# Moving the block-inverse join one pipeline turn earlier, with the per-engine schedules rebalanced around it

A Trainium2 kernel in raw Bass, reviewed for correctness before it was run.

## The reference

~~~python
import numpy as np
import jax
import jax.numpy as jnp
def _softmax(x, axis=-1):
    return jax.nn.softmax(x, axis=axis)
def _gelu(x):
    return jax.nn.gelu(x, approximate=True)
def _silu(x):
    return jax.nn.silu(x)
def _sigmoid(x):
    return jax.nn.sigmoid(x)
def _layernorm(x, axis=-1, eps=1e-05):
    m = jnp.mean(x, axis=axis, keepdims=True)
    v = jnp.var(x, axis=axis, keepdims=True)
    return (x - m) / jnp.sqrt(v + eps)
def _scatter_add(tgt, idx, src, axis=0):
    return tgt.at[idx].add(src)
def _segment_sum(src, seg, n):
    return jax.ops.segment_sum(src, seg, n)
kernel_name = 'mk_sandwich_d1_jaxref_r8_f8dc60'
def setup_inputs(seed: int=0):
    np.random.seed(seed)
    _w = jnp.asarray
    def _L0_attn_setup():
        import jax, jax.numpy as jnp
        import numpy as np
        from jax import lax
        B, S, HID = (4, 256, 256)
        NH, DK, DV = (32, 64, 64)
        KDIM, VDIM = (NH * DK, NH * DV)
        CONV_DIM = 2 * KDIM + VDIM
        K_CONV = 4
        EPS = 1e-06
        def _l2norm(x):
            return x * lax.rsqrt(jnp.sum(x * x, -1, keepdims=True) + EPS)
        key = jax.random.key(seed)
        ks = jax.random.split(key, 8)
        return {'hidden_states': jax.random.normal(ks[0], (B, S, HID), jnp.float32), 'w_qkvz': jax.random.normal(ks[1], (2 * KDIM + 2 * VDIM, HID), jnp.float32) * 0.02, 'w_ba': jax.random.normal(ks[2], (2 * NH, HID), jnp.float32) * 0.02, 'conv_w': jax.random.normal(ks[3], (CONV_DIM, 1, K_CONV), jnp.float32) * 0.5, 'A_log': jnp.log(jax.random.uniform(ks[4], (NH,), jnp.float32, 0.1, 16.0)), 'dt_bias': jnp.ones((NH,), jnp.float32), 'norm_weight': jnp.ones((DV,), jnp.float32), 'w_out': jax.random.normal(ks[5], (HID, VDIM), jnp.float32) * 0.02}
    _L0_attn_in = _L0_attn_setup()
    def _L0_ffn_setup():
        import jax, jax.numpy as jnp
        import numpy as np
        HIDDEN = 256
        INTER = 1024
        BATCH, LOCAL_SEQ = (2, 512)
        key = jax.random.key(seed)
        k1, k2, k3 = jax.random.split(key, 3)
        h_shard = jax.random.normal(k1, (BATCH, LOCAL_SEQ, HIDDEN), dtype=jnp.float32)
        w_gate_up = jax.random.normal(k2, (2 * INTER, HIDDEN), dtype=jnp.float32) * 0.02
        w_down = jax.random.normal(k3, (HIDDEN, INTER), dtype=jnp.float32) * 0.02
        return {'h_shard': h_shard, 'w_gate_up': w_gate_up, 'w_down': w_down}
    _L0_ffn_in = _L0_ffn_setup()
    _d = {'L0_attn_hidden_states': _L0_attn_in['hidden_states'], 'L0_attn_w_qkvz': _L0_attn_in['w_qkvz'], 'L0_attn_w_ba': _L0_attn_in['w_ba'], 'L0_attn_conv_w': _L0_attn_in['conv_w'], 'L0_attn_A_log': _L0_attn_in['A_log'], 'L0_attn_dt_bias': _L0_attn_in['dt_bias'], 'L0_attn_norm_weight': _L0_attn_in['norm_weight'], 'L0_attn_w_out': _L0_attn_in['w_out'], 'L0_ffn_w_gate_up': _L0_ffn_in['w_gate_up'], 'L0_ffn_w_down': _L0_ffn_in['w_down']}
    _x0 = _d['L0_attn_hidden_states']
    _d['L0_attn_hidden_states'] = jax.random.normal(jax.random.fold_in(jax.random.key(seed), 1), (16, 256, 256), dtype=_x0.dtype)
    del _x0
    return _d
def reference(L0_attn_hidden_states, L0_attn_w_qkvz, L0_attn_w_ba, L0_attn_conv_w, L0_attn_A_log, L0_attn_dt_bias, L0_attn_norm_weight, L0_attn_w_out, L0_ffn_w_gate_up, L0_ffn_w_down):
    def _L0_attn_ref(hidden_states, w_qkvz, w_ba, conv_w, A_log, dt_bias, norm_weight, w_out):
        import jax, jax.numpy as jnp
        import numpy as np
        from jax import lax
        B, S, HID = (4, 256, 256)
        NH, DK, DV = (32, 64, 64)
        KDIM, VDIM = (NH * DK, NH * DV)
        CONV_DIM = 2 * KDIM + VDIM
        K_CONV = 4
        EPS = 1e-06
        def _l2norm(x):
            return x * lax.rsqrt(jnp.sum(x * x, -1, keepdims=True) + EPS)
        Bsz, Sl, _ = hidden_states.shape
        qkvz = (hidden_states @ w_qkvz.T).reshape(Bsz, Sl, NH, 2 * DK + 2 * DV)
        q, k, v, z = jnp.split(qkvz, [DK, 2 * DK, 2 * DK + DV], axis=-1)
        ba = (hidden_states @ w_ba.T).reshape(Bsz, Sl, NH, 2)
        b, a = (ba[..., 0], ba[..., 1])
        mixed = jnp.concatenate([q.reshape(Bsz, Sl, -1), k.reshape(Bsz, Sl, -1), v.reshape(Bsz, Sl, -1)], -1)
        mixed = jnp.swapaxes(mixed, 1, 2)
        mixed = lax.conv_general_dilated(mixed, conv_w, (1,), [(K_CONV - 1, 0)], dimension_numbers=('NCH', 'OIH', 'NCH'), feature_group_count=CONV_DIM)
        mixed = jnp.swapaxes(mixed, 1, 2)
        qf, kf, vf = jnp.split(mixed, [KDIM, 2 * KDIM], axis=-1)
        q = qf.reshape(Bsz, Sl, NH, DK)
        k = kf.reshape(Bsz, Sl, NH, DK)
        v = vf.reshape(Bsz, Sl, NH, DV)
        g = -jnp.exp(A_log) * jax.nn.softplus(a + dt_bias)
        beta = jax.nn.sigmoid(b)
        q = _l2norm(q) * DK ** (-0.5)
        k = _l2norm(k)
        qs = jnp.moveaxis(q, 1, 0)
        ks_ = jnp.moveaxis(k, 1, 0)
        vs = jnp.moveaxis(v, 1, 0)
        gs = jnp.moveaxis(g, 1, 0)
        bs = jnp.moveaxis(beta, 1, 0)
        def step(Sstate, xs):
            q_t, k_t, v_t, g_t, b_t = xs
            Sstate = Sstate * jnp.exp(g_t)[..., None, None]
            kv = jnp.einsum('bhk,bhkv->bhv', k_t, Sstate)
            delta = (v_t - kv) * b_t[..., None]
            Sstate = Sstate + k_t[..., :, None] * delta[..., None, :]
            o_t = jnp.einsum('bhk,bhkv->bhv', q_t, Sstate)
            return (Sstate, o_t)
        S0 = jnp.zeros((Bsz, NH, DK, DV), q.dtype)
        _, o = lax.scan(step, S0, (qs, ks_, vs, gs, bs))
        o = jnp.moveaxis(o, 0, 1)
        var = jnp.mean(o * o, -1, keepdims=True)
        o = o * lax.rsqrt(var + EPS) * norm_weight * jax.nn.sigmoid(z)
        return o.reshape(Bsz, Sl, VDIM) @ w_out.T
    def _L0_ffn_ref(h_shard, w_gate_up, w_down):
        import jax, jax.numpy as jnp
        import numpy as np
        HIDDEN = 256
        INTER = 1024
        BATCH, LOCAL_SEQ = (2, 512)
        batch, local_seq, hidden = h_shard.shape
        gate_up = jnp.einsum('bsh,oh->bso', h_shard, w_gate_up)
        gate, up = jnp.split(gate_up, 2, axis=-1)
        h = jax.nn.silu(gate) * up
        out = jnp.einsum('bsi,hi->bsh', h, w_down)
        return out
    x = L0_attn_hidden_states
    x = x + _layernorm(_L0_attn_ref(_layernorm(x, axis=-1), L0_attn_w_qkvz, L0_attn_w_ba, L0_attn_conv_w, L0_attn_A_log, L0_attn_dt_bias, L0_attn_norm_weight, L0_attn_w_out), axis=-1)
    x = x + _layernorm(_L0_ffn_ref(_layernorm(x, axis=-1), L0_ffn_w_gate_up, L0_ffn_w_down), axis=-1)
    return x
_drawn_inputs = setup_inputs
def setup_inputs(seed=0):
    import zlib
    import numpy as np
    out = dict(_drawn_inputs(seed))
    spreads = {'L0_attn_dt_bias': (1.0, 0.6), 'L0_attn_norm_weight': (1.0, 0.2)}
    factors = {}
    for name, (base, spread) in spreads.items():
        noise = np.random.default_rng([zlib.crc32(name.encode()), seed]).standard_normal(out[name].shape)
        drawn = base * np.exp(spread * noise) if base else spread * noise
        out[name] = jnp.asarray(drawn.astype(out[name].dtype))
    for name, factor in factors.items():
        out[name] = (out[name] * factor).astype(out[name].dtype)
    return out
~~~

## The kernel before

This version passed the check below.

Parts that the change does not touch are left out, as marked.

~~~python
from contextlib import ExitStack
import concourse.bass as bass
from concourse import mybir
def gated_delta_sandwich(nc, x, w_qkvz, w_ba, conv_w, a_log, dt_bias, norm_w, w_out, w_gu, w_dn,
                         c_ident, c_masks, c_ones, c_eye, out):
    F32 = mybir.dt.float32
    ALU = mybir.AluOpType
    ACT = mybir.ActivationFunctionType
    AX = mybir.AxisListType
    P = 128
    HID = 256
    HT = HID // P
    TOK = x.shape[0]
    SEQ = 256
    TB = 512
    NSP = TOK // TB
    TT = TB // P
    NHG = 8
    D = 64
    C = 64
    NCH = SEQ // C
    PAIRS = 2
    G = PAIRS * TB // C
    GP = G // PAIRS
    PS = G // NCH
    STEPS = NHG * NSP
    B = 32
    UNITS = 2 * 2 * G
    TAPS = 4
    NH = 32
    INTER = 1024
    IT = INTER // P
    EPS_LN = 1e-5
    EPS_QK = 1e-6
    BIG = 1e18
    ctx = ExitStack()
    with ctx:
        def sb(name, shape):
            return ctx.enter_context(nc.sbuf_tensor(name, shape, F32))
        def sem(name):
            return ctx.enter_context(nc.semaphore(name))
        def scratch(name, shape):
            return nc.dram_tensor(name, shape, F32, kind="Internal").ap()
# ... lines 44 to 95 left out
        banks = [ctx.enter_context(nc.psum_tensor(f"bank{i}", [P, 512], F32)) for i in range(8)]
# ... lines 97 to 122 left out
        with ExitStack() as s1:
            def sb1(name, shape):
                return s1.enter_context(nc.sbuf_tensor(name, shape, F32))
            def sem1(name):
                return s1.enter_context(nc.semaphore(name))
# ... lines 128 to 152 left out
            CONSTS = 16 * 8
# ... lines 154 to 323 left out
        with ExitStack() as s2:
            def sems(names):
                return (s2.enter_context(nc.semaphore(n)) for n in names.split())
            xw_in, cw_in, wo_in, gc_in, k_wide_in, v_wide_in, kt_wide_in, a_un_in, z_in, a_d_out, zx_d_out = sems(
                "xw_in cw_in wo_in gc_in k_wide_in v_wide_in kt_wide_in a_un_in z_in a_d_out zx_d_out")
            XW, CW, GCB, WIDE, AUN, ZIN, ADO, ZXO = 32, 16, 64, 32, 32, 96, 64, 32
# ... lines 330 to 340 left out
            VTAPS = 2 * (TAPS - 1)
# ... lines 342 to 347 left out
            with nc.Block() as block:
                @block.sync
                def _(sync):
# ... lines 351 to 359 left out
                    def load_wo(e):
                        wait(sp, op_full, e.at(2, -2))
                        sp.dma_start(wo[e.par][:, :, :].rearrange("p a h -> p (a h)"), w_out[e.index() // NSP]) \
                            .then_inc(wo_in, 16)
# ... lines 364 to 390 left out
                    def units(m):
                        wait(sp, mats_done, m.at(4, 4))
                        for h in range(2):
                            for k in range(2):
# ... lines 395 to 404 left out
                    def scatter_z(n):
# ... lines 406 to 409 left out
                        wait(sp, zr_full, n.at(4))
                        wait(sp, zoff_full, n.at(2))
                        sp.wait_ge(zx_d_out, n.at(ZXO, ZXO))
                        for h in range(2):
                            for k in range(2):
                                u, r = (2 * h + k) * G, D * h + B * k
                                sp.dma_start(z_wide[r:r + B, :, r:r + B],
                                             z_d[u:u + G].rearrange("g i j -> i g j")).then_inc(z_in, 16)
                        for h in range(2):
                            u = 2 * h * G
                            sp.dma_start(x_top[D * h:D * h + B, :, :],
                                         x_d[u:u + G].rearrange("g i j -> i g j")).then_inc(z_in, 16)
                    def turn(n, e, m, load=True):
                        if e:
# ... lines 424 to 451 left out
                def _(pool):
                    own = Own(pool, pool_self)
                    def differences(m):
                        pool.wait_ge(gc_in, m.at(GCB, GCB))
                        wait(pool, mats_done, m.at(4))
                        nc.gpsimd.tensor_tensor(dec_a[:, :, :], gcrow[:, :, :], col(gccol[:, :]).broadcast_to([P, G, C]),
                                                ALU.subtract).then_inc(diff_done, 1)
# ... lines 459 to 467 left out
                    def conv_v(m):
                        for a in range(PAIRS):
                            pool.wait_ge(tap_done, m.at(6, 5 + a))
                            for d in range(1, TAPS):
# ... lines 472 to 477 left out
                                nc.gpsimd.tensor_tensor(t[:, :, d:SEQ], t[:, :, d:SEQ], prod[:, :, 0:SEQ - d], ALU.add) \
                                    .then_inc(v_added, 1)
                    def clamp(m):
                        for a in range(PAIRS):
                            pool.wait_ge(z_exp, m.at(2, a + 1))
                            pool.sem_inc(pool_gate, 1)
                            nc.gpsimd.tensor_scalar(z_tmp[:, a, :], z_tmp[:, a, :], BIG, 0.0, ALU.min, ALU.max) \
                                .then_inc(z_clamped, 1)
                    def scale_q(m):
                        pool.wait_ge(egrow_done, m.at(1, 1))
                        wait(pool, o_full, m.at(1, -1))
                        wait(pool, state_done, m.at(3, -3))
                        pool.sem_inc(pool_gate, 1)
                        nc.gpsimd.tensor_copy(e_end[m.par][:, :], gcrow[:, :, C - 1])
                        for a in range(PAIRS):
                            pool.wait_ge(conv_done, m.at(4, 3 + a))
                            nc.gpsimd.tensor_tensor(
                                q_g[m.par][:, a * GP:(a + 1) * GP, :],
                                kq[m.par][:, 1, a, :].rearrange("p (g c) -> p g c", c=C),
                                gcrow[:, a * GP:(a + 1) * GP, :], ALU.mult).then_inc(qg_done, 1)
                    def scale_decays(m):
                        pool.wait_ge(cols_done, m.at(1, 1))
# ... lines 500 to 515 left out
                            nc.gpsimd.tensor_tensor(gate[:, a, :], gate[:, a, :], l_z[n.par][:, a, :], ALU.add) \
                                .then_inc(comb_done, 1)
                    def turn(n, e, m):
                        if n:
                            square_q(n)
                        if m:
                            differences(m)
                            conv_v(m)
                            mask(m)
                            clamp(m)
                        if n:
                            combine(n)
                        if m:
                            scale_q(m)
                            scale_decays(m)
                            double(m)
                        own.turn()
                    turn(None, None, Step(None, 0))
                    turn(None, Step(None, 0), Step(None, 1))
                    turn(Step(None, 0), Step(None, 1), Step(None, 2))
                    turn(Step(None, 1), Step(None, 2), Step(None, 3))
                    with pool.Fori(1, STEPS // 2 - 1) as i:
                        turn(Step(i, 0), Step(i, 1), Step(i, 2))
                        turn(Step(i, 1), Step(i, 2), Step(i, 3))
                    turn(Step(None, STEPS - 2), Step(None, STEPS - 1), None)
                    turn(Step(None, STEPS - 1), None, None)
                @block.scalar
                def _(act):
                    own = Own(act, act_self)
                    def decays(m):
                        act.wait_ge(diff_done, m.at(1, 1))
                        k = own.mark(nc.scalar.activation(dec_p[:, :, :], dec_a[:, :, :], ACT.Abs))
# ... lines 548 to 552 left out
                        nc.scalar.activation(gcrow[:, :, :], gcrow[:, :, :], ACT.Exp).then_inc(egrow_done, 1)
                    def tile_out(m, s):
                        act.wait_ge(proj_full, m.at(8, s + 1))
                        if s >= 6:
# ... lines 557 to 581 left out
                    def scale_wo(e):
                        act.wait_ge(wo_in, e.at(16, 16))
                        nc.scalar.activation(wo[e.par][:, :, :], wo[e.par][:, :, :], ACT.Identity, scale=nw[:, 0:1]) \
                            .then_inc(wo_done, 1)
                    def squares(m):
                        act.wait_ge(v_added, m.at(VTAPS, VTAPS))
                        for a in range(PAIRS):
                            act.wait_ge(ktok_full, m.at(2, a + 1))
                            nc.scalar.activation(k_tok[:, a * GP:(a + 1) * GP, :],
                                                 banks[2 + a][:, :].rearrange("p (g c) -> p g c", c=C), ACT.Square) \
                                .then_inc(ksq_done, 1)
# ... lines 593 to 596 left out
                            nc.scalar.activation(l_z[m.par][:, a, :], z_tmp[:, a, :], ACT.Ln, bias=1.0).then_inc(z_log, 1)
                    def norms(m):
                        act.wait_ge(sumk_done, m.at(2, 2))
                        k = own.mark(nc.scalar.activation(lnk, sumk, ACT.Ln, bias=EPS_QK))
                        own.need(k)
                        nc.scalar.activation(r_k, lnk, ACT.Exp, scale=-0.5).then_inc(rk_done, 1)
                    def turn_inverse(e):
                        act.wait_ge(inv_done, e.at(1, 1))
                        nc.scalar.copy(t_un[:, :, :], x_un[:, :, :].rearrange("u i j -> u j i")).then_inc(zt_done, 1)
                    def join_inner(n):
                        wait(act, op_full, n.at(2))
                        for a in range(PAIRS):
                            act.wait_ge(p1_full, n.at(2, a + 1))
                            nc.scalar.copy(p1[:, a * GP:(a + 1) * GP, :],
                                           banks[2 + a][:, 0:GP * B].rearrange("p (g c) -> p g c", c=B)) \
                                .then_inc(p1_done, 1)
                    def join_outer(n):
                        for a in range(PAIRS):
                            act.wait_ge(zoff_full, n.at(2, a + 1))
                            for h in range(2):
                                r = D * h
                                ins = nc.scalar.mul(z_wide[r:r + B, a * GP:(a + 1) * GP, r + B:r + 2 * B],
                                                    banks[2 + a][r:r + B, 0:GP * B].rearrange("p (g c) -> p g c", c=B), -1.0)
                            ins.then_inc(zoff_done, 1)
                    def delta_out(n, c):
                        act.wait_ge(zr_full, n.at(4, c + 1))
                        nc.scalar.copy(delta[:, :, :], banks[4][:, 256:512].rearrange("p (a j) -> p a j", j=C)) \
                            .then_inc(delta_done, 1)
                    def square_o(n):
                        act.wait_ge(o_full, n.at(1, 1))
                        wait(act, op_full, n.at(2))
                        for a in range(PAIRS):
                            nc.scalar.activation(u_sq[:, a, :], banks[6 + a][:, :], ACT.Square).then_inc(usq_done, 1)
# ... lines 630 to 633 left out
                        for a in range(PAIRS):
                            act.wait_ge(ss_full, n.at(2, a + 1))
                            nc.scalar.activation(gate[:, a, :], banks[a][:, :], ACT.Ln, bias=D * EPS_QK * EPS_QK) \
                                .then_inc(var_log, 1)
                    def gates(n):
                        for a in range(PAIRS):
                            act.wait_ge(comb_done, n.at(2, a + 1))
                            nc.scalar.activation(gate[:, a, :], gate[:, a, :], ACT.Exp, scale=-0.5).then_inc(gate_done, 1)
                    def turn(n, e, m):
                        if m:
                            tile_out(m, 0)
                        if n:
                            join_inner(n)
                        if m:
                            tile_out(m, 1)
                        if n:
                            join_outer(n)
                            delta_out(n, 0)
                        if m:
                            tile_out(m, 2)
                            tile_out(m, 3)
                        if n:
                            delta_out(n, 1)
                        if m:
                            tile_out(m, 4)
                            v_taps(m, 0)
                            tile_out(m, 5)
                        if n:
                            delta_out(n, 2)
                        if m:
                            decays(m)
                            v_taps(m, 1)
                            tile_out(m, 6)
                            tile_out(m, 7)
                        if n:
                            delta_out(n, 3)
                            square_o(n)
                        if e:
                            scale_wo(e)
                        if m:
                            squares(m)
                        if n:
                            log_var(n, m)
                        if m:
                            norms(m)
                        if n:
                            gates(n)
                        if m:
                            log_z(m)
                        if e:
                            turn_inverse(e)
                        own.turn()
                    turn(None, None, Step(None, 0))
                    turn(None, Step(None, 0), Step(None, 1))
                    turn(Step(None, 0), Step(None, 1), Step(None, 2))
                    turn(Step(None, 1), Step(None, 2), Step(None, 3))
                    with act.Fori(1, STEPS // 2 - 1) as i:
                        turn(Step(i, 0), Step(i, 1), Step(i, 2))
                        turn(Step(i, 1), Step(i, 2), Step(i, 3))
                    turn(Step(None, STEPS - 2), Step(None, STEPS - 1), None)
                    turn(Step(None, STEPS - 1), None, None)
                @block.vector
                def _(dve):
# ... lines 697 to 701 left out
                    def conv_tap(m, s, d):
                        t = kq[m.par][:, s // 2, s % 2, :].rearrange("p (s t) -> p s t", t=SEQ)
                        src = banks[s % 2][:, :].rearrange("p (s t) -> p s t", t=SEQ)
                        if d == 1:
                            dve.wait_ge(tap_done, m.at(6, s + 1))
                        else:
                            own.need(last_tap[0])
                        w = s * TAPS + TAPS - 1 - d
                        ins = nc.vector.scalar_tensor_tensor(t[:, :, d:SEQ], src[:, :, 0:SEQ - d], cw[:, w:w + 1],
                                                             t[:, :, d:SEQ], ALU.mult, ALU.add)
                        if d == TAPS - 1:
                            ins.then_inc(conv_done, 1)
                        else:
                            last_tap[0] = own.mark(ins)
                    def eliminate(j, after):
# ... lines 717 to 731 left out
                    last_sub = [0]
                    def between(m, taps, e, columns):
                        ahead = max(len(taps) - len(columns), 0)
                        for i in range(max(len(taps), len(columns))):
# ... lines 736 to 758 left out
                    def scale_v(m):
                        wait(dve, zr_full, m.at(4, -4))
                        for a in range(PAIRS):
# ... lines 762 to 765 left out
                            nc.vector.tensor_tensor(v_r[m.par][:, g, :], banks[2 + a][:, :].rearrange("p (g c) -> p g c", c=C),
                                                    col(br[:, g]).broadcast_to([P, GP, C]), ALU.mult).then_inc(vr_done, 1)
                    cols_mark = [0]
                    def columns(m):
# ... lines 770 to 776 left out
                    def matrices(m, s):
# ... lines 778 to 780 left out
                        if s == 0:
                            dve.wait_ge(deca_done, m.at(1, 1))
                            dve.wait_ge(decp_done, m.at(1, 1))
                            wait(dve, p1_full, m.at(2, -2))
                            wait(dve, a_d_out, m.at(ADO, -ADO))
                            wait(dve, o_full, m.at(1, -1))
                        nc.vector.tensor_tensor(a_mat[m.par][:, g, :], src[:, :, 0, :], dec_a[:, g, :], ALU.mult)
                        nc.vector.tensor_tensor(p_t[m.par][:, g, :], src[:, :, 1, :], dec_p[:, g, :], ALU.mult) \
                            .then_inc(mats_done, 1)
                    decayed = [0]
                    four = [P, PS, C]
                    def residual(n, c):
                        dve.wait_ge(ks_full, n.at(3, c))
                        k = own.mark(nc.vector.tensor_tensor(
                            rhs[:, :, :], banks[4][:, 0:256].rearrange("p (a j) -> p a j", j=C),
                            col(b_eg[n.par][:, c:G:NCH]).broadcast_to(four), ALU.mult))
                        own.need(k)
                        nc.vector.tensor_tensor(rhs[:, :, :], grp(v_r[n.par], c), rhs[:, :, :], ALU.subtract) \
                            .then_inc(rhs_done, 1)
                    def decay_state(n, c):
                        if c == 1:
                            dve.wait_ge(qg_done, n.at(2, 2))
                        decayed[0] = own.mark(nc.vector.tensor_tensor(
                            s_dec[:, :, :], state[c % 2][:, :, :],
                            col(e_end[n.par][:, c:G:NCH]).broadcast_to(four), ALU.mult))
                    def new_state(n, c):
                        new = state[(c + 1) % 2]
                        psum = banks[5][:, 0:256].rearrange("p (a j) -> p a j", j=C)
                        dve.wait_ge(st_full, n.at(3, c + 1))
                        if c:
                            own.need(decayed[0])
                            nc.vector.tensor_tensor(new[:, :, :], psum, s_dec[:, :, :], ALU.add).then_inc(state_done, 1)
                        else:
                            nc.vector.tensor_copy(new[:, :, :], psum).then_inc(state_done, 1)
                    decayed = [0]
                    def gated(n):
                        for a in range(PAIRS):
                            dve.wait_ge(gate_done, n.at(2, a + 1))
                            nc.vector.tensor_tensor(u_sq[:, a, :], banks[6 + a][:, :], gate[:, a, :], ALU.mult) \
                                .then_inc(og_done, 1)
                    def accumulate(n, k):
                        dve.wait_ge(op_full, n.at(2, k + 1))
                        t0 = (n.index() % NSP) * TT + 2 * k
                        part = acc[:, bass.ds(t0, 2), :] if n.reg is not None else acc[:, t0:t0 + 2, :]
                        nc.vector.tensor_tensor(part, part, banks[k][:, :].rearrange("p (t h) -> p t h", h=HID), ALU.add) \
                            .then_inc(acc_done, 1)
                    TAPS_D = [range(6), range(8, 12), range(0), range(0)]
                    COLS_D = [range(0), range(4), range(7, 14), range(17, 24)]
                    TAPS_KS = [range(6, 8), range(0), range(0), range(0)]
                    COLS_KS = [range(0), range(4, 7), range(14, 17), range(0)]
                    COLS_LAST = [range(24, 26), range(26, B - 1)]
                    def turn(n, e, m):
                        for c in range(NCH):
                            if n and c:
                                residual(n, c)
                                if c < NCH - 1:
                                    decay_state(n, c)
                            between(m, TAPS_D[c], e, COLS_D[c])
                            if n and c < NCH - 1:
                                new_state(n, c)
                            if m and c == 0:
                                tail(m)
                            between(m, TAPS_KS[c], e, COLS_KS[c])
                        if m:
                            sum_k(m)
                            scale_k(m)
                        between(None, range(0), e, COLS_LAST[0])
                        if m:
                            columns(m)
                        if n:
                            gated(n)
                        if m:
                            scale_v(m)
                        between(None, range(0), e, COLS_LAST[1])
                        for s in range(NCH):
                            if n and s < 2:
                                accumulate(n, s)
                            if m:
                                matrices(m, s)
                        own.turn()
                    turn(None, None, Step(None, 0))
                    turn(None, Step(None, 0), Step(None, 1))
                    turn(Step(None, 0), Step(None, 1), Step(None, 2))
# ... lines 864 to 868 left out
                    turn(Step(None, STEPS - 1), None, None)
                @block.tensor
                def _(pe):
                    def gate_small():
                        pe.sem_inc(pe_gate2, 1)
                    def project(m, s):
                        if s == 0:
                            pe.wait_ge(xw_in, m.at(XW, XW))
                        if s >= 6:
                            pe.wait_ge(v_prod, m.at(VTAPS, (TAPS - 1) * (s - 5)))
                        elif s >= 2:
                            pe.wait_ge(conv_done, m.at(4, s - 1))
                        else:
                            wait(pe, acc_done, m.at(2, s - 5))
                        for h in range(HT):
                            ins = nc.tensor.matmul(banks[s % 2][:, :], w_sb[:, h, s * P:(s + 1) * P], xT[:, h, :],
                                                   start=(h == 0), stop=(h == HT - 1))
                        ins.then_inc(proj_full, 1)
                    def k_tokens(m, n):
                        pe.wait_ge(k_wide_in, m.at(WIDE, WIDE))
                        for a in range(PAIRS):
                            if n:
                                pe.wait_ge(zoff_done, n.at(2, a + 1))
                            else:
                                wait(pe, mats_done, m.at(4, a - 1))
                            for i in range(GP):
                                ins = nc.tensor.matmul(banks[2 + a][:, i * C:(i + 1) * C], k_wide[m.par][:, a * GP + i, :],
                                                       eye64, start=True, stop=True)
                            ins.then_inc(ktok_full, 1)
                    def v_tokens(m):
                        pe.wait_ge(v_wide_in, m.at(WIDE, WIDE))
                        for a in range(PAIRS):
                            pe.wait_ge(kt_done, m.at(2, a + 1))
                            for i in range(GP):
                                ins = nc.tensor.matmul(banks[2 + a][:, i * C:(i + 1) * C], v_wide[:, a * GP + i, :],
                                                       eye64, start=True, stop=True)
                            ins.then_inc(vtok_full, 1)
                    def scores(m, s):
                        if s < 2:
                            pe.wait_ge(vr_done, m.at(2, s + 1))
                        else:
                            pe.wait_ge(mats_done, m.at(4, s - 1))
                        for i in range(NCH):
                            t0 = (s % 2) * SEQ + i * C
                            ins = nc.tensor.matmul(banks[2 + s % 2][:, i * P:(i + 1) * P],
                                                   k_wide[m.par][:, s * NCH + i, :], kq[m.par][:, :, s // 2, t0:t0 + C],
                                                   start=True, stop=True)
                        ins.then_inc(score_full, 1)
                    def join_inner(n, e):
                        pe.wait_ge(z_in, n.at(ZIN, ZIN))
                        gate_small()
                        for a in range(PAIRS):
                            if e:
                                pe.wait_ge(mats_done, e.at(4, 3 + a))
                            else:
                                pe.wait_ge(zoff_done, n.at(2, a - 1))
                            gate_small()
                            for i in range(GP):
                                for h in range(2):
                                    top, low = slice(D * h, D * h + B), slice(D * h + B, D * h + D)
                                    ins = nc.tensor.matmul(banks[2 + a][top, i * B:(i + 1) * B],
                                                           a_mat[n.par][low, a * GP + i, 0:B], z_wide[low, a * GP + i, low],
                                                           start=True, stop=True)
                            ins.then_inc(p1_full, 1)
                    def join_outer(n):
                        for a in range(PAIRS):
                            pe.wait_ge(p1_done, n.at(2, a + 1))
                            gate_small()
                            for i in range(GP):
                                for h in range(2):
                                    top = slice(D * h, D * h + B)
                                    ins = nc.tensor.matmul(banks[2 + a][top, i * B:(i + 1) * B],
                                                           x_top[top, a * GP + i, :], p1[top, a * GP + i, :],
                                                           start=True, stop=True)
                            ins.then_inc(zoff_full, 1)
                    def key_state(n, c):
                        pe.wait_ge(state_done, n.at(3, c))
                        for i in range(PS):
                            ins = nc.tensor.matmul(banks[4][:, i * C:(i + 1) * C], k_wide[n.par][:, i * NCH + c, :],
                                                   state[c % 2][:, i, :], start=True, stop=True)
                        ins.then_inc(ks_full, 1)
                    def solve(n, c):
                        if c:
                            pe.wait_ge(rhs_done, n.at(3, c))
                        else:
                            pe.wait_ge(zoff_done, n.at(2, 2))
                        for i in range(PS):
                            g = i * NCH + c
                            ins = nc.tensor.matmul(banks[4][:, 256 + i * C:256 + (i + 1) * C], z_wide[:, g, :],
                                                   rhs[:, i, :] if c else v_r[n.par][:, g, :], start=True, stop=True)
                        ins.then_inc(zr_full, 1)
                    def advance(n, c):
                        if c == 0:
                            pe.wait_ge(kt_wide_in, n.at(WIDE, WIDE))
                            wait(pe, og_done, n.at(2))
                            pe.wait_ge(qg_done, n.at(2, 2))
                        pe.wait_ge(delta_done, n.at(4, c + 1))
                        if c < NCH - 1:
                            for i in range(PS):
                                g = i * NCH + c
                                ins = nc.tensor.matmul(banks[5][:, i * C:(i + 1) * C], kt_wide[n.par][:, g, :],
                                                       delta[:, i, :], start=True, stop=True)
                            ins.then_inc(st_full, 1)
                        else:
                            gate_small()
                        for i in range(PS):
                            g = i * NCH + c
                            col0 = (i % 2) * SEQ + c * C
                            for h in range(2):
                                half = slice(D * h, D * h + D)
                                o = banks[6 + i // 2][half, col0:col0 + C]
                                if c:
                                    nc.tensor.matmul(o, state[c % 2][half, i, :], q_g[n.par][half, g, :],
                                                     start=True, stop=False)
                                ins = nc.tensor.matmul(o, delta[half, i, :], p_t[n.par][half, g, :],
                                                       start=(c == 0), stop=True)
                        if c == NCH - 1:
                            ins.then_inc(o_full, 1)
                    def sum_squares(n, m):
                        pe.wait_ge(qsq_done, n.at(1, 1))
                        for a in range(PAIRS):
                            pe.wait_ge(usq_done, n.at(2, a + 1))
                            if m:
                                pe.wait_ge(z_exp, m.at(2, a + 1))
                            else:
                                pe.wait_ge(acc_done, n.at(2, a - 1))
                            nc.tensor.matmul(banks[a][:, :], ones[:, 0, :], u_sq[:, a, :], start=True, stop=False)
                            nc.tensor.matmul(banks[a][:, :], ones[:, 1, :], q_sq[:, a, :], start=False, stop=True) \
                                .then_inc(ss_full, 1)
                    def project_out(n):
                        pe.wait_ge(og_done, n.at(2, 2))
                        pe.wait_ge(wo_done, n.at(1, 1))
                        for k in range(2):
                            pe.wait_ge(var_log, n.at(2, k + 1))
                            for t in range(2):
                                for a in range(PAIRS):
                                    ins = nc.tensor.matmul(banks[k][:, t * HID:(t + 1) * HID],
                                                           u_sq[:, a, (2 * k + t) * P:(2 * k + t + 1) * P],
                                                           wo[n.par][:, a, :], start=(a == 0), stop=(a == PAIRS - 1))
                            ins.then_inc(op_full, 1)
                    def turn(n, e, m):
                        if m:
                            project(m, 0)
                        if n:
                            join_inner(n, e)
                        if m:
                            project(m, 1)
                        if n:
                            join_outer(n)
                        for c in range(NCH):
                            if n and c:
                                key_state(n, c)
                            if m and c:
                                project(m, 2 * c + 1)
                            if n:
                                solve(n, c)
                            if m and c < NCH - 1:
                                project(m, 2 * c + 2)
                            if n:
                                advance(n, c)
                        if m:
                            k_tokens(m, n)
                        if n:
                            sum_squares(n, m)
                        if m:
                            v_tokens(m)
                        if n:
                            project_out(n)
                        if m:
                            for s in range(NCH):
                                scores(m, s)
                    turn(None, None, Step(None, 0))
                    turn(None, Step(None, 0), Step(None, 1))
                    turn(Step(None, 0), Step(None, 1), Step(None, 2))
                    turn(Step(None, 1), Step(None, 2), Step(None, 3))
                    with pe.Fori(1, STEPS // 2 - 1) as i:
                        turn(Step(i, 0), Step(i, 1), Step(i, 2))
                        turn(Step(i, 1), Step(i, 2), Step(i, 3))
                    turn(Step(None, STEPS - 2), Step(None, STEPS - 1), None)
                    turn(Step(None, STEPS - 1), None, None)
        with ExitStack() as s3:
            def sems3(names):
                return (s3.enter_context(nc.semaphore(n)) for n in names.split())
# ... lines 1052 to 1057 left out
            at = dec_p[:, :, :].rearrange("p g c -> p (g c)").rearrange("p (t h) -> p t h", h=HID)
            x1 = a_mat[0][:, :, :].rearrange("p g c -> p (g c)").rearrange("p (t h) -> p t h", h=HID)
            yo = k_tok[:, :, :].rearrange("p g c -> p (g c)").rearrange("p (t h) -> p t h", h=HID)
            xs = q_sq
            sg = gate
            gs = u_sq
            hT = flat(v_wide)[:, 0:0 + 2048].rearrange("p (i t) -> p i t", t=TB)
            hT2 = flat(z_wide)[:, 0:2048].rearrange("p (i t) -> p i t", t=TB)
            stats = rhs[:, 0, 0:24].rearrange("p (t s) -> p t s", s=6)
            mv = rhs[:, 1, 0:8].rearrange("p (t s) -> p t s", s=2)
            rstd = rhs[:, 2, 0:4]
            def inner(i):
                return (hT if i < IT // 2 else hT2)[:, i % (IT // 2), :]
            wf_in, xr_in, y_out = sems3("wf_in xr_in y_out")
            var_ready, var_ln, rstd_ready, xn_ready, xT_ready, xT_copied = sems3(
# ... lines 1073 to 1075 left out
            NORMS = 3
            with nc.Block() as block:
# ... lines 1078 to 1104 left out
                def _(act):
                    def block_of_tokens(i):
# ... lines 1107 to 1117 left out
                        for k in range(IT):
                            s = sg[:, k % 2, :]
                            act.wait_ge(gu_full, i * IT + k + 1)
                            act.wait_ge(h_done, i * IT + k - 1) if k >= 2 else wait(act, h_done, i * IT)
                            nc.scalar.activation(s, banks[2 + 2 * (k % 2)][:, :], ACT.Exp, scale=-1.0).then_inc(g_exp, 1)
                            act.wait_ge(g_clamped, i * IT + k + 1)
# ... lines 1124 to 1213 left out
def kernel(L0_attn_hidden_states, L0_attn_w_qkvz, L0_attn_w_ba, L0_attn_conv_w, L0_attn_A_log, L0_attn_dt_bias,
# ... lines 1215 to 1244 left out
    for name, a in named.items():
        a = np.ascontiguousarray(a)
        arrays[f"in_{name}"] = a
        aps.append(nc.dram_tensor(f"in_{name}", a.shape, mb.dt.from_np(a.dtype), kind="ExternalInput").ap())
    aps.append(nc.dram_tensor("out_y", (batch * seq, hid), mb.dt.float32, kind="ExternalOutput").ap())
# ... lines 1250 to 1253 left out
~~~

## The change

The kernel runs a three-deep software pipeline: `m` projects, `e` inverts, `n` scans. The change moves the join of the 32×32 inverse blocks from the start of the scan turn to the end of the inversion turn, so a step can solve as soon as its turn opens. The join's PSUM moves from banks 2 and 3 to banks 4 and 5, which the scan of the previous step has finished with by then. VectorE's elimination columns and taps, ScalarE's order and GpSimd's clamp are rearranged so that the inverse is ready earlier.

~~~diff
--- before.py
+++ after.py
@@ -521,14 +521,14 @@
                         if m:
                             differences(m)
                             conv_v(m)
                             mask(m)
-                            clamp(m)
+                            scale_q(m)
                         if n:
                             combine(n)
                         if m:
-                            scale_q(m)
                             scale_decays(m)
+                            clamp(m)
                             double(m)
                         own.turn()
                     turn(None, None, Step(None, 0))
                     turn(None, Step(None, 0), Step(None, 1))
@@ -602,22 +602,22 @@
                         nc.scalar.activation(r_k, lnk, ACT.Exp, scale=-0.5).then_inc(rk_done, 1)
                     def turn_inverse(e):
                         act.wait_ge(inv_done, e.at(1, 1))
                         nc.scalar.copy(t_un[:, :, :], x_un[:, :, :].rearrange("u i j -> u j i")).then_inc(zt_done, 1)
-                    def join_inner(n):
-                        wait(act, op_full, n.at(2))
-                        for a in range(PAIRS):
-                            act.wait_ge(p1_full, n.at(2, a + 1))
+                    def join_inner(e):
+                        wait(act, op_full, e.at(2))
+                        for a in range(PAIRS):
+                            act.wait_ge(p1_full, e.at(2, a + 1))
                             nc.scalar.copy(p1[:, a * GP:(a + 1) * GP, :],
-                                           banks[2 + a][:, 0:GP * B].rearrange("p (g c) -> p g c", c=B)) \
+                                           banks[4 + a][:, 0:GP * B].rearrange("p (g c) -> p g c", c=B)) \
                                 .then_inc(p1_done, 1)
-                    def join_outer(n):
-                        for a in range(PAIRS):
-                            act.wait_ge(zoff_full, n.at(2, a + 1))
+                    def join_outer(e):
+                        for a in range(PAIRS):
+                            act.wait_ge(zoff_full, e.at(2, a + 1))
                             for h in range(2):
                                 r = D * h
                                 ins = nc.scalar.mul(z_wide[r:r + B, a * GP:(a + 1) * GP, r + B:r + 2 * B],
-                                                    banks[2 + a][r:r + B, 0:GP * B].rearrange("p (g c) -> p g c", c=B), -1.0)
+                                                    banks[4 + a][r:r + B, 0:GP * B].rearrange("p (g c) -> p g c", c=B), -1.0)
                             ins.then_inc(zoff_done, 1)
                     def delta_out(n, c):
                         act.wait_ge(zr_full, n.at(4, c + 1))
                         nc.scalar.copy(delta[:, :, :], banks[4][:, 256:512].rearrange("p (a j) -> p a j", j=C)) \
@@ -639,40 +639,37 @@
                         for a in range(PAIRS):
                             act.wait_ge(comb_done, n.at(2, a + 1))
                             nc.scalar.activation(gate[:, a, :], gate[:, a, :], ACT.Exp, scale=-0.5).then_inc(gate_done, 1)
                     def turn(n, e, m):
-                        if m:
-                            tile_out(m, 0)
                         if n:
-                            join_inner(n)
-                        if m:
-                            tile_out(m, 1)
-                        if n:
-                            join_outer(n)
                             delta_out(n, 0)
                         if m:
-                            tile_out(m, 2)
-                            tile_out(m, 3)
+                            for s in range(3):
+                                tile_out(m, s)
                         if n:
                             delta_out(n, 1)
                         if m:
+                            tile_out(m, 3)
+                            decays(m)
                             tile_out(m, 4)
                             v_taps(m, 0)
-                            tile_out(m, 5)
                         if n:
                             delta_out(n, 2)
                         if m:
-                            decays(m)
+                            tile_out(m, 5)
                             v_taps(m, 1)
                             tile_out(m, 6)
+                        if n:
+                            delta_out(n, 3)
+                        if m:
                             tile_out(m, 7)
                         if n:
-                            delta_out(n, 3)
                             square_o(n)
+                        if m:
+                            squares(m)
                         if e:
                             scale_wo(e)
-                        if m:
-                            squares(m)
+                            turn_inverse(e)
                         if n:
                             log_var(n, m)
                         if m:
                             norms(m)
@@ -680,9 +677,10 @@
                             gates(n)
                         if m:
                             log_z(m)
                         if e:
-                            turn_inverse(e)
+                            join_inner(e)
+                            join_outer(e)
                         own.turn()
                     turn(None, None, Step(None, 0))
                     turn(None, Step(None, 0), Step(None, 1))
                     turn(Step(None, 0), Step(None, 1), Step(None, 2))
@@ -823,13 +821,12 @@
                         t0 = (n.index() % NSP) * TT + 2 * k
                         part = acc[:, bass.ds(t0, 2), :] if n.reg is not None else acc[:, t0:t0 + 2, :]
                         nc.vector.tensor_tensor(part, part, banks[k][:, :].rearrange("p (t h) -> p t h", h=HID), ALU.add) \
                             .then_inc(acc_done, 1)
-                    TAPS_D = [range(6), range(8, 12), range(0), range(0)]
-                    COLS_D = [range(0), range(4), range(7, 14), range(17, 24)]
-                    TAPS_KS = [range(6, 8), range(0), range(0), range(0)]
-                    COLS_KS = [range(0), range(4, 7), range(14, 17), range(0)]
-                    COLS_LAST = [range(24, 26), range(26, B - 1)]
+                    TAPS_D = [range(3), range(6, 9), range(9, 12), range(0)]
+                    COLS_D = [range(0), range(6), range(8, 14), range(17, B - 1)]
+                    TAPS_KS = [range(3, 6), range(0), range(0), range(0)]
+                    COLS_KS = [range(0), range(6, 8), range(14, 17), range(0)]
                     def turn(n, e, m):
                         for c in range(NCH):
                             if n and c:
                                 residual(n, c)
@@ -843,16 +840,14 @@
                             between(m, TAPS_KS[c], e, COLS_KS[c])
                         if m:
                             sum_k(m)
                             scale_k(m)
-                        between(None, range(0), e, COLS_LAST[0])
                         if m:
                             columns(m)
                         if n:
                             gated(n)
                         if m:
                             scale_v(m)
-                        between(None, range(0), e, COLS_LAST[1])
                         for s in range(NCH):
                             if n and s < 2:
                                 accumulate(n, s)
                             if m:
@@ -883,15 +878,12 @@
                         for h in range(HT):
                             ins = nc.tensor.matmul(banks[s % 2][:, :], w_sb[:, h, s * P:(s + 1) * P], xT[:, h, :],
                                                    start=(h == 0), stop=(h == HT - 1))
                         ins.then_inc(proj_full, 1)
-                    def k_tokens(m, n):
+                    def k_tokens(m):
                         pe.wait_ge(k_wide_in, m.at(WIDE, WIDE))
                         for a in range(PAIRS):
-                            if n:
-                                pe.wait_ge(zoff_done, n.at(2, a + 1))
-                            else:
-                                wait(pe, mats_done, m.at(4, a - 1))
+                            wait(pe, mats_done, m.at(4, a - 1))
                             for i in range(GP):
                                 ins = nc.tensor.matmul(banks[2 + a][:, i * C:(i + 1) * C], k_wide[m.par][:, a * GP + i, :],
                                                        eye64, start=True, stop=True)
                             ins.then_inc(ktok_full, 1)
@@ -913,32 +905,29 @@
                             ins = nc.tensor.matmul(banks[2 + s % 2][:, i * P:(i + 1) * P],
                                                    k_wide[m.par][:, s * NCH + i, :], kq[m.par][:, :, s // 2, t0:t0 + C],
                                                    start=True, stop=True)
                         ins.then_inc(score_full, 1)
-                    def join_inner(n, e):
-                        pe.wait_ge(z_in, n.at(ZIN, ZIN))
+                    def join_inner(e):
+                        pe.wait_ge(z_in, e.at(ZIN, ZIN))
+                        wait(pe, delta_done, e.at(4))
+                        wait(pe, state_done, e.at(3))
                         gate_small()
                         for a in range(PAIRS):
-                            if e:
-                                pe.wait_ge(mats_done, e.at(4, 3 + a))
-                            else:
-                                pe.wait_ge(zoff_done, n.at(2, a - 1))
-                            gate_small()
                             for i in range(GP):
                                 for h in range(2):
                                     top, low = slice(D * h, D * h + B), slice(D * h + B, D * h + D)
-                                    ins = nc.tensor.matmul(banks[2 + a][top, i * B:(i + 1) * B],
-                                                           a_mat[n.par][low, a * GP + i, 0:B], z_wide[low, a * GP + i, low],
+                                    ins = nc.tensor.matmul(banks[4 + a][top, i * B:(i + 1) * B],
+                                                           a_mat[e.par][low, a * GP + i, 0:B], z_wide[low, a * GP + i, low],
                                                            start=True, stop=True)
                             ins.then_inc(p1_full, 1)
-                    def join_outer(n):
-                        for a in range(PAIRS):
-                            pe.wait_ge(p1_done, n.at(2, a + 1))
+                    def join_outer(e):
+                        for a in range(PAIRS):
+                            pe.wait_ge(p1_done, e.at(2, a + 1))
                             gate_small()
                             for i in range(GP):
                                 for h in range(2):
                                     top = slice(D * h, D * h + B)
-                                    ins = nc.tensor.matmul(banks[2 + a][top, i * B:(i + 1) * B],
+                                    ins = nc.tensor.matmul(banks[4 + a][top, i * B:(i + 1) * B],
                                                            x_top[top, a * GP + i, :], p1[top, a * GP + i, :],
                                                            start=True, stop=True)
                             ins.then_inc(zoff_full, 1)
                     def key_state(n, c):
@@ -1006,38 +995,39 @@
                                                            u_sq[:, a, (2 * k + t) * P:(2 * k + t + 1) * P],
                                                            wo[n.par][:, a, :], start=(a == 0), stop=(a == PAIRS - 1))
                             ins.then_inc(op_full, 1)
                     def turn(n, e, m):
-                        if m:
-                            project(m, 0)
-                        if n:
-                            join_inner(n, e)
-                        if m:
-                            project(m, 1)
-                        if n:
-                            join_outer(n)
                         for c in range(NCH):
                             if n and c:
                                 key_state(n, c)
                             if m and c:
-                                project(m, 2 * c + 1)
+                                project(m, 2 * c)
                             if n:
                                 solve(n, c)
-                            if m and c < NCH - 1:
-                                project(m, 2 * c + 2)
+                            if m:
+                                project(m, 2 * c + 1 if c else 0)
                             if n:
                                 advance(n, c)
-                        if m:
-                            k_tokens(m, n)
+                            if m and c == 0:
+                                project(m, 1)
+                        if m:
+                            k_tokens(m)
                         if n:
                             sum_squares(n, m)
                         if m:
                             v_tokens(m)
                         if n:
                             project_out(n)
-                        if m:
-                            for s in range(NCH):
-                                scores(m, s)
+                        if e:
+                            join_inner(e)
+                        if m:
+                            scores(m, 0)
+                            scores(m, 1)
+                        if e:
+                            join_outer(e)
+                        if m:
+                            scores(m, 2)
+                            scores(m, 3)
                     turn(None, None, Step(None, 0))
                     turn(None, Step(None, 0), Step(None, 1))
                     turn(Step(None, 0), Step(None, 1), Step(None, 2))
                     turn(Step(None, 1), Step(None, 2), Step(None, 3))
~~~

## The check

The check is the build for the chip, then a run in the instruction-level simulator with its race detector on. The run must end, and the outputs must be finite and agree with the reference within bounds. The ways it can end:

A. it passes
B. a data race: two accesses to the same memory (SBUF, PSUM or DRAM) that nothing orders, a PSUM bank conflict among them
C. a semaphore race: a wait that different increments can meet, or an increment or clear that is not ordered with a wait and can change what the wait sees
D. deadlock or hang: instructions wait on each other for ever, whether the build finds the cycle, the simulator stops, or the run times out
E. NaN or inf turns up in an output or on the way
F. wrong values: finite, but they differ from the reference by more than the check allows
G. a read of memory that was never written or still holds another tile's data, or an access out of bounds
H. the build refuses the kernel: no space, an operand or instruction that the hardware rules do not allow, or a check of the builder such as low-precision accumulation
I. the chip stops the program with an error

## The review, before the run

With m=t, e=t-1 and n=t-2, the join of e now runs in turn t after `project_out(n)`.

**Banks 4 and 5, ordering: safe.**
- Before `join_inner(e)`, PE waits `delta_done, e.at(4)`. That is all four `delta_out(n)` reads of bank 4.
- PE also waits `state_done, e.at(3)`, which is all three `new_state(n)` reads of bank 5.
- `residual(n,3)` read bank 4 before `solve(n,3)`, through `rhs_done`.
- `join_outer` overwrites each bank only after `p1_done`.
- The next `solve(n,0)` waits `zoff_done, n.at(2, 2)`, so ScalarE has left both banks.

**Banks 2 and 3: safe.** `k_tokens` waits `mats_done, m.at(4, a - 1)`, i.e. 4e+3 and 4e+4. Those are the last `matrices(e, 2+a)` reads.

**Banks 0 and 1: safe.** The `conv_done`, `v_prod`, `z_exp`, `var_log` and `acc_done` waits still match the new project order.

**p1: safe as far as shown.** ScalarE now waits `op_full, e.at(2)`, so `project_out(n)` has finished. It waits `zoff_full` before the next `square_o`. This fits p1 sharing space with an operand of `project_out`.

**a_mat, z_wide, x_top, t_un, x_un: safe.**
- `a_mat[e.par]` is the opposite parity from the matrices being written.
- `scatter_z` waits `zr_full` and `zoff_full` of the previous step.
- z_in(e) follows zx_d_out(e). The next turn's elimination starts after `residual(n,1)`, which follows that chain.

**Cycles among the compute engines: none found.**
- Before `delta_out(n,1)` ScalarE needs only projections 0 to 2. Before `delta_out(n,3)` it needs projection 6, which needs `v_taps(m,0)`. PE issues these in a compatible order.
- `combine(n)` no longer waits behind clamp. `log_z(m)` now waits behind `scale_decays(m)`, hence `columns(m)`, which needs the earlier `norms(m)`.
- Taps 0..11 and columns 0..30 are each covered once.

**SyncE order: open.** PE blocks on `z_in, e.at(ZIN, ZIN)` before `scores(m, 0)`, while `units(m)` waits `mats_done, m.at(4, 4)`. If the omitted SyncE turn issues `units(m)` before the scatter of e, the two wait on each other for ever. The unchanged queue works only if the scatter comes first. That order is plausible, because the inverse ended before the matrices in the old schedule too.

**Least trusted: the partitions read by ScalarE `join_inner(e)`.**
- PE writes `banks[4 + a][top, i * B:(i + 1) * B]` with `top = slice(D * h, D * h + B)`, which is partitions 0–31 and 64–95 only.
- ScalarE copies `banks[4 + a][:, 0:GP * B]`, which is all 128 partitions and 256 columns.
- In the old version banks 2 and 3 had been filled on all partitions by `scores`, so the idle rows held finite leftovers.
- In steady state `key_state` fills bank 4 and `advance` fills bank 5, so the leftovers are again finite.
- The first join runs in `turn(None, Step(None, 0), Step(None, 1))`. There n is None, so no `key_state`, `solve` or `advance` has run. Both new waits are for 0.
- In this phase nothing has written partitions 32–63 and 96–127 of banks 4 and 5. Only the first phase could have, and no line shown does so. A 64-column b/a projection need not cover all 128 partitions.
- If they are unwritten, the copy carries NaN into `p1`. `join_outer` uses only `p1[top, ...]`, so the final output may stay clean. A finite check along the way would still stop there.
- Copying only the two `top` ranges would remove the dependence.

**Numerics:** the algebra is unchanged; only the bank and the time differ. `z_wide` blocks and matmul shapes are as before.

Chances: A 0.30, B 0.05, C 0.01, D 0.14, E 0.33, F 0.02, G 0.13, H 0.01, I 0.01.
Forecast: E.

## The result

The version read memory that it had not written, or went out of bounds.

~~~text
RuntimeError: Attempt to read data for psum tensor bank5 (id: 6) accessed memory that's partially uninitialized
~~~

## The repair

A later version passed the same check. Against the failing version:

~~~diff
--- before.py
+++ after.py
@@ -601,21 +601,23 @@
                         own.need(k)
                         nc.scalar.activation(r_k, lnk, ACT.Exp, scale=-0.5).then_inc(rk_done, 1)
                     def turn_inverse(e):
                         act.wait_ge(inv_done, e.at(1, 1))
                         nc.scalar.copy(t_un[:, :, :], x_un[:, :, :].rearrange("u i j -> u j i")).then_inc(zt_done, 1)
                     def join_inner(e):
                         wait(act, op_full, e.at(2))
                         for a in range(PAIRS):
                             act.wait_ge(p1_full, e.at(2, a + 1))
-                            nc.scalar.copy(p1[:, a * GP:(a + 1) * GP, :],
-                                           banks[4 + a][:, 0:GP * B].rearrange("p (g c) -> p g c", c=B)) \
-                                .then_inc(p1_done, 1)
+                            for h in range(2):
+                                top = slice(D * h, D * h + B)
+                                ins = nc.scalar.copy(p1[top, a * GP:(a + 1) * GP, :],
+                                                     banks[4 + a][top, 0:GP * B].rearrange("p (g c) -> p g c", c=B))
+                            ins.then_inc(p1_done, 1)
                     def join_outer(e):
                         for a in range(PAIRS):
                             act.wait_ge(zoff_full, e.at(2, a + 1))
                             for h in range(2):
                                 r = D * h
                                 ins = nc.scalar.mul(z_wide[r:r + B, a * GP:(a + 1) * GP, r + B:r + 2 * B],
                                                     banks[4 + a][r:r + B, 0:GP * B].rearrange("p (g c) -> p g c", c=B), -1.0)
                             ins.then_inc(zoff_done, 1)
                     def delta_out(n, c):
~~~

## Why

**The fault.** ScalarE's copy in `join_inner(e)` reads more partitions of the bank than the join's matmuls write. PE writes `banks[4 + a][top, i * B:(i + 1) * B]` with `top = slice(D * h, D * h + B)`. With D = 64 and B = 32 that is partitions 0–31 and 64–95. G is 2·512/64 = 16 and GP is 8, so the eight values of `i` cover columns 0–255. ScalarE then copies `banks[4 + a][:, 0:GP * B]`, which is the same 256 columns on all 128 partitions. Partitions 32–63 and 96–127 must hold something from an earlier writer, or the read touches unwritten memory.

**Why it was hidden before.** The read was equally wide in the passing version, but it went to banks 2 and 3. The first join ran there in the third turn. By then `k_tokens`, `v_tokens` and `scores` of earlier turns had written banks 2 and 3 on all partitions. The idle rows were initialised leftovers.

**The order of events now.**
- The bank names come from `psum_tensor(f"bank{i}", ...)`, so `bank5` is `banks[4 + a]` with a = 1.
- The first join runs in `turn(None, Step(None, 0), Step(None, 1))`, where n is None. No `advance`, `key_state` or `solve` has run.
- `wait(pe, state_done, e.at(3))` and `wait(pe, delta_done, e.at(4))` concern earlier steps. For step 0 there are none, so they order nothing.
- PE fills 64 of the 128 partitions of bank 5. ScalarE passes `act.wait_ge(p1_full, e.at(2, a + 1))` and reads all 128. That matches "partially uninitialized".
- From the third turn on, `advance(n, 0)` writes columns 0–255 of bank 5 before the join. `new_state` reads all partitions of those columns and passed in the earlier version. So the fault belongs to the first join only.

The message names no instruction or turn. That placement follows from the code and from the repair, which changes nothing but this copy.

**Bank 4.** The a = 0 copy of bank 4 comes first in ScalarE's program, yet the tool named bank 5. By that order, the idle rows of bank 4 had been written. No line shown writes them before the first join, so a left-out line must have done so. Which one is not settled.

**The repair.** The new loop `for h in range(2):` with `top = slice(D * h, D * h + B)` narrows both operands of the copy. It now reads `banks[4 + a][top, 0:GP * B]`, exactly the rows PE wrote in the same join. The line `ins.then_inc(p1_done, 1)` stays outside the `h` loop, so `p1_done` still rises twice per step and PE's waits hold. The bare first copy followed by an increment on the second is the form `join_outer` already used.

This is a cure and not a mask: the read no longer depends on what else has used the bank. It should not alter a needed value, because the only reader of `p1` shown is `p1[top, a * GP + i, :]` in `join_outer`. The line that places `p1`, and so any memory it shares, is left out.

**What has nothing to do with it.** The reordered projections, taps, elimination columns, `clamp` and `scale_q`, and the new waits of PE, are the same in the version that passed. So is the SyncE order. The later pass shows that none of them is a further fault under this check.

## On a chip

Probably only the checker objects: the Trainium skill's page "PSUM — Partial Sum Buffer" says that a fresh process reads 0.0 everywhere in PSUM and that within a process nothing resets the data, which persists from earlier kernels, so the copy would bring zeros or stale rows into partitions 32–63 and 96–127 of `p1`. In the code shown `join_outer` reads only `p1[top, ...]`, so those rows reach no result; this was not run on a chip.

## The review in hindsight

The review found the cause and chose another letter. It named the right copy, the right partitions and the right turn: "In this phase nothing has written partitions 32–63 and 96–127 of banks 4 and 5." The deciding step was to compare the rows PE writes with the rows ScalarE reads, and then to ask who had filled the rest when n is None.

The choice went wrong at "If they are unwritten, the copy carries NaN into `p1`." That took for granted that the read would be let through and that the trouble would show as a value. The read itself is the earlier event, and it is case G by definition. The review's own next step left E resting on a finite check along the way, as it said itself: `join_outer` uses only `p1[top, ...]`, so a NaN in the idle rows would reach no output in the code shown. With the spread cut off there, the read was the likelier place for a failure, yet G got 0.13 against 0.33 for E.

It treated banks 4 and 5 alike. The tool named only bank 5, and what had filled bank 4 lies in left-out lines, so that is no blame.

Its open point about the SyncE order is closed by the later pass, in which that order is unchanged.

## What to carry to other kernels

When a change moves an intermediate result to another PSUM bank, compare the partitions and columns each reader takes with those the matmuls write, because a read that is too wide can live on leftovers of the old bank. Do this for the first pipeline turn, where the stages that usually fill the new bank have not yet run and the waits on earlier steps order nothing. A read of unwritten rows can be refused at the read, even when no later instruction uses those rows. Check that no reader needs the other rows, then narrow the read to the rows written. Keep the semaphore count: here the increment sits on the last of two ScalarE copies, which run in one strict FIFO queue; pieces that may finish out of order, such as DMAs, need more than that.
